# A change to a kernel

A Trainium2 kernel in raw Bass. Each change is traced through the code before it is run; then its result is given, and at the end why.

## The inputs

From the reference program:

~~~python
kernel_name = 'mk_prb_d1_jaxref_r8_938b06'
~~~

The reference program's inputs, by name, type and shape:

~~~text
L0_attn_x: float32 [16, 256, 128]
L0_attn_ln1_w: float32 [128]
L0_attn_ln1_b: float32 [128]
L0_attn_Wqk: float32 [32, 128]
L0_attn_bqk: float32 [32]
L0_attn_Wv: float32 [256, 128]
L0_attn_bv: float32 [256]
L0_attn_Wg: float32 [256, 128]
L0_attn_bg: float32 [256]
L0_attn_Wo: float32 [128, 256]
L0_attn_bo: float32 [128]
L0_attn_ln2_w: float32 [128]
L0_attn_ln2_b: float32 [128]
L0_attn_gamma: float32 [4, 32]
L0_attn_beta: float32 [4, 32]
L0_attn_pos_emb: float32 [65]
L0_ffn_W_r: float32 [128, 128]
L0_ffn_W_k: float32 [128, 128]
L0_ffn_W_v: float32 [128, 128]
L0_ffn_mu_r: float32 [128]
L0_ffn_mu_k: float32 [128]
~~~

## The kernel

This version passes the check below. Parts that the changes do not touch are left out, as marked.

~~~python
from contextlib import ExitStack
import concourse.bass as bass
from concourse import mybir
ALU = mybir.AluOpType
ACT = mybir.ActivationFunctionType
AXIS = mybir.AxisListType
F32 = mybir.dt.float32
BF16 = mybir.dt.bfloat16
F32R = mybir.dt.float32r
P = 128
SEQ = 256
D = 128
QK = 32
E = 256
EC = E // P
GROUP = 64
HG = P // GROUP
UNIT = 512
NB = UNIT // SEQ
NT = UNIT // P
NG = UNIT // GROUP
NX = 4
BLOCK = 32
HT = NT // 2
MAX_REL = 32
WARM = 13
EPS = 1e-5
W_QK, W_V, W_G, W_O, W_R, W_K, W_F = 0, 64, 320, 576, 832, 960, 1088
W_ALL = 1216
V_LN1W, V_LN1B, V_MUR, V_MUK, V_BG, V_BQK, V_HEADS = 0, 1, 2, 3, 4, 6, 7
V_ALL = 11
R_BV, R_BO, R_LN2W, R_LN2B = 0, 256, 384, 512
R_POS = R_ALL = 640
C_ID, C_ROPE, C_HEADEYE = 0, 128, 384
C_FLIP = C_ALL = 416
def block_kernel(nc, x, weights, vectors, rows, consts, out):
    tokens = x.shape[0] * x.shape[1]
    units = tokens // UNIT
    final = units - 1
    assert x.shape[1] == SEQ and tokens % UNIT == 0 and units >= NX
    x_units = x.rearrange("(u b) (t p) d -> u p (b t) d", b=NB, p=P)
    out_units = out.rearrange("(u b) (t p) d -> u p (b t) d", b=NB, p=P)
    ratio_rows = nc.dram_tensor("ratio_rows", (2, UNIT), F32, kind="Internal").ap()
    with ExitStack() as ctx:
        def sb(name, shape, dt=F32):
            return ctx.enter_context(nc.sbuf_tensor(name, shape, dt))
        def sem(name):
            return ctx.enter_context(nc.semaphore(name))
# ... lines 49 to 65 left out
        X = [sb(f"X{b}", [P, NT, D]) for b in range(NX)]
        st = sb("st", [P, NT, 6])
        mv = [sb(f"mv{p}", [P, NT, 2]) for p in range(2)]
        var = [sb(f"var{p}", [P, 2, NT]) for p in range(2)]
        rstd = [sb(f"rstd{p}", [P, 2, NT]) for p in range(2)]
        q_half = sb("q_half", [P, NT])
        q = sb("q", [P, BLOCK])
        qT = [sb(f"qT{p}", [P, BLOCK]) for p in range(2)]
        Q = [sb(f"Q{p}", [P, UNIT]) for p in range(2)]
        shift = sb("shift", [P, NT])
        xa = sb("xa", [P, NT, D])
        xhi = sb("xhi", [P, UNIT], F32R)
        xlo = sb("xlo", [P, UNIT], F32R)
        xnT = sb("xnT", [P, NB, SEQ + 1])
        step = sb("step", [P, NB, SEQ])
        xr = sb("xr", [P, NB, SEQ])
# ... lines 82 to 85 left out
        ffn = sb("ffn", [P, UNIT])
        xb = sb("xb", [P, NT, D])
        rest = sb("rest", [P, UNIT])
        s = sb("s", [2 * QK, UNIT])
        Z = sb("Z", [P, NB, SEQ])
# ... lines 91 to 95 left out
        g = [sb(f"g{p}", [P, EC, UNIT]) for p in range(2)]
        a1 = sb("a1", [P, NT, GROUP])
        a2 = sb("a2", [P, NT, P])
        kvs = sb("kvs", [3 * QK, NB, E], F32R)
        lqs = sb("lqs", [3 * QK, UNIT], F32R)
        gated = sb("gated", [P, EC, UNIT])
        st2 = sb("st2", [P, NT, 6])
        mv2 = sb("mv2", [P, NT, 2])
        var3 = sb("var3", [P, NT])
        rstd3 = sb("rstd3", [P, NT])
        o1 = sb("o1", [P, NT, D])
        Y = [sb(f"Y{p}", [P, NT, D]) for p in range(2)]
        ps = ctx.enter_context(nc.psum_tensor("ps", [P, 8, 512], F32))
# ... lines 109 to 119 left out
        p_last = [p_o, p_k]
        def p_xa(n):
            return ps[:, 5 if n == 0 else 3, :]
# ... lines 123 to 130 left out
        y_stored = [sem(f"y_stored{p}") for p in range(2)]
        setup_pool, idle_ready, heads_built = sem("setup_pool"), sem("idle_ready"), sem("heads_built")
# ... lines 133 to 135 left out
        sums_ready, means_ready, wo_ready = sem("sums_ready"), sem("means_ready"), sem("wo_ready")
        vbias_ready, obias_ready = sem("vbias_ready"), sem("obias_ready")
        first_rstd_ready = sem("first_rstd_ready")
        stats_ready, aggr_ready, var_ready = sem("stats_ready"), sem("aggr_ready"), sem("var_ready")
        rstd_ready, q_half_ready = sem("rstd_ready"), sem("q_half_ready")
        q_ready, qT_ready = sem("q_ready"), sem("qT_ready")
        shift_ready = sem("shift_ready")
        xa_ready, xaT_done = sem("xa_ready"), sem("xaT_done")
        xhi_ready, xlo_ready, xnT_ready = sem("xhi_ready"), sem("xlo_ready"), sem("xnT_ready")
        step_ready, mix_ready = sem("step_ready"), sem("mix_ready")
        qk_done, s_ready, Z_ready = sem("qk_done"), sem("s_ready"), sem("Z_ready")
        heads_done, lk_done = sem("heads_done"), sem("lk_done")
        heads_ready, lk_ready = sem("heads_ready"), sem("lk_ready")
# ... lines 149 to 151 left out
        r_done, rt_ready = sem("r_done"), sem("rt_ready")
        ffnv_done, ffn_ready = sem("ffnv_done"), sem("ffn_ready")
        xb_ready, rest_ready = sem("xb_ready"), sem("rest_ready")
        kv_done, kvh_ready, kv_ready = sem("kv_done"), sem("kvh_ready"), sem("kv_ready")
        lq_ready = sem("lq_ready")
        att_done, gated_ready, o_done = sem("att_done"), sem("gated_ready"), sem("o_done")
        stats3_ready, aggr3_ready, var3_ready, rstd3_ready, o1_ready, y_ready = (
            sem("stats3_ready"), sem("aggr3_ready"), sem("var3_ready"), sem("rstd3_ready"),
            sem("o1_ready"), sem("y_ready"))
        def wait_input(eng, n):
            if n == 0:
                for h in range(2):
                    eng.wait_ge(first_loaded[h], 16)
            else:
                eng.wait_ge(x_loaded[n % NX], 16 * (n // NX if n % NX == 0 else n // NX + 1))
        block = ctx.enter_context(nc.Block())
        @block.sync
        def _(sp):
            def load(n):
                if n >= NX:
                    sp.wait_ge(xa_ready, NT * (n - NX + 1))
                    sp.wait_ge(xb_ready, n - NX + 1)
                sp.dma_start(X[n % NX][:], x_units[n]).then_inc(x_loaded[n % NX], 16)
            def store_ratio(n):
                sp.wait_ge(qT_ready, n + 1)
                if n >= 2:
                    sp.wait_ge(q_loaded[n % 2], 16 * (n // 2))
                blocks = ratio_rows[n % 2].rearrange("(t b j) -> b t j", t=NT, j=BLOCK)
                for b in range(P // BLOCK):
                    sp.dma_start(blocks[b], qT[n % 2][b * BLOCK:b * BLOCK + NT, :]).then_inc(q_stored, 16)
            def spread_ratio(n):
                sp.wait_ge(q_stored, 16 * (P // BLOCK) * (n + 1))
                if n >= 2:
                    sp.wait_ge(xnT_ready, n - 1)
                sp.dma_start(Q[n % 2][:], ratio_rows[n % 2:n % 2 + 1, :].to_broadcast([P, UNIT])
                             ).then_inc(q_loaded[n % 2], 16)
            def store(n):
                sp.wait_ge(y_ready, NT * (n + 1))
                sp.dma_start(out_units[n], Y[n % 2][:]).then_inc(y_stored[n % 2], 16)
            sp.dma_start(X[0][:, 0:HT, :], x_units[0][:, 0:HT, :]).then_inc(first_loaded[0], 16)
            sp.dma_start(w[:, 0:W_O], weights[:, 0:W_O]).then_inc(w_loaded, 16)
            load(1)
            lower = consts[2 * QK:P, C_ROPE:C_ROPE + SEQ]
            sp.dma_start(Z[2 * QK:P, :, :], lower.unsqueeze(1).to_broadcast([P - 2 * QK, NB, SEQ])
                         ).then_inc(rope_loaded, 16)
            flip = consts[0:GROUP, C_FLIP:C_FLIP + GROUP]
            sp.dma_start(kb[GROUP:P, :].rearrange("p (c j) -> p c j", c=NG),
                         flip.unsqueeze(1).to_broadcast([GROUP, NG, GROUP])).then_inc(flip_loaded, 16)
            skewed = bass.AP(rows.tensor, R_POS, [[1, GROUP], [0, NG], [1, GROUP]])
            sp.dma_start(qb[GROUP:P, :].rearrange("p (c i) -> p c i", c=NG), skewed
                         ).then_inc(bias_loaded, 16)
            store_ratio(0)
            sp.dma_start(w[:, W_O:W_ALL], weights[:, W_O:W_ALL]).then_inc(w_rest_loaded, 16)
            spread_ratio(0)
            load(2)
            load(3)
            store_ratio(1)
            spread_ratio(1)
            for u in range(units):
                if u:
                    store(u - 1)
                if u + 2 < units:
                    store_ratio(u + 2)
                    spread_ratio(u + 2)
                if u + NX < units:
                    load(u + NX)
            for t in range(NT):
                sp.wait_ge(y_ready, NT * final + t + 1)
                sp.dma_start(out_units[final][:, t:t + 1, :], Y[final % 2][:, t:t + 1, :]
                             ).then_inc(y_stored[final % 2], 16)
            for p in range(2):
                stores = (units + 1 - p) // 2 + (NT - 1 if p == final % 2 else 0)
                sp.wait_ge(y_stored[p], 16 * stores)
        @block.gpsimd
        def _(pool):
            pool.memset(mhalf[:], -0.5).then_inc(setup_pool, 1)
            pool.memset(idle[:], 1.0).then_inc(idle_ready, 1)
            for b in range(NB):
                pool.memset(xnT[:, b, 0:1], 0.0).then_inc(setup_pool, 1)
            pool.memset(a2[:], 0.0).then_inc(setup_pool, 1)
            pool.memset(kb[0:QK, :], 0.0).then_inc(setup_pool, 1)
            pool.memset(q[:], 0.0).then_inc(setup_pool, 1)
            pool.wait_ge(idle_ready, 1)
            pool.wait_ge(setup_pool, 4 + NB)
            def rstds(n):
                pool.wait_ge(var_ready, 2 * (n + 1))
                if n >= 2:
                    pool.wait_ge(q_ready, n - 1)
                    pool.wait_ge(xa_ready, NT * (n - 1))
                pool.tensor_tensor(rstd[n % 2][:], var[n % 2][:], mhalf[:], ALU.pow).then_inc(rstd_ready, 1)
            def steps(n):
                pool.wait_ge(xnT_ready, n + 1)
                if n:
                    pool.wait_ge(mix_ready, 2 * n)
                pool.tensor_tensor(step[:], xnT[:, :, 1:SEQ + 1], xnT[:, :, 0:SEQ],
                                   ALU.subtract).then_inc(step_ready, 1)
            def rotary_inputs(n):
                pool.wait_ge(s_ready, n + 1)
                if n:
                    pool.wait_ge(heads_done, n)
                pool.tensor_tensor(Z[0:2 * QK, :, :], s[:].rearrange("p (b n) -> p b n", b=NB),
                                   rope[0:2 * QK, :].unsqueeze(1).to_broadcast([2 * QK, NB, SEQ]),
                                   ALU.mult).then_inc(Z_ready, 1)
            def low_queries(n, before, count):
                pool.wait_ge(before, count)
                pool.wait_ge(heads_ready, 3 * (n + 1))
                if n:
                    pool.wait_ge(att_done, EC * n)
                pool.tensor_tensor(lqs[QK:2 * QK, :], qb[0:QK, :], lqs[0:QK, :].bitcast(F32),
                                   ALU.subtract).then_inc(lq_ready, 1)
                pool.wait_ge(lq_ready, n + 1)
            def residuals(u):
                pool.wait_ge(row_loaded, 16)
                wait_input(pool, u)
                if u:
                    pool.wait_ge(rest_ready, u)
                pool.tensor_tensor(xb[:], X[u % NX][:], ln2b.unsqueeze(1).to_broadcast([P, NT, D]),
                                   ALU.add).then_inc(xb_ready, 1)
            def squares(u):
                pool.wait_ge(kr_ready, u + 1)
                if u:
                    pool.wait_ge(ffnv_done, u)
                pool.tensor_tensor(kact[:], kr[:], kr[:], ALU.mult).then_inc(kact_ready, 1)
            def rests(u):
                pool.wait_ge(ffn_ready, u + 1)
                pool.wait_ge(xb_ready, u + 1)
                if u:
                    pool.wait_ge(y_ready, NT * u)
                pool.tensor_tensor(rest[:], ffn[:], xb[:].rearrange("p t d -> p (t d)"),
                                   ALU.add).then_inc(rest_ready, 1)
            def rstd3s(u):
                pool.wait_ge(var3_ready, u + 1)
                if u:
                    pool.wait_ge(y_ready, NT * u)
                pool.tensor_tensor(rstd3[:], var3[:], mhalf[:, 0, :], ALU.pow).then_inc(rstd3_ready, 1)
            pool.wait_ge(var_ready, 2)
            for half, ready in ((1, first_rstd_ready), (0, rstd_ready)):
                pool.tensor_tensor(rstd[0][:, half, :], var[0][:, half, :], mhalf[:, half, :], ALU.pow
                                   ).then_inc(ready, 1)
            pool.wait_ge(cst_loaded, 16)
            pool.wait_ge(vec_loaded, 16)
            for h in range(4):
                pool.tensor_scalar(heads[:, h * QK:(h + 1) * QK], cst[:, C_HEADEYE:C_HEADEYE + QK],
                                   vec[:, V_HEADS + h:V_HEADS + h + 1], None, ALU.mult
                                   ).then_inc(heads_built, 1)
            rstds(1)
            steps(0)
            low_queries(0, step_ready, 1)
            for u in range(units):
                if u:
                    rstd3s(u - 1)
                residuals(u)
                if u + 2 < units:
                    rstds(u + 2)
                if u + 1 < units:
                    steps(u + 1)
                    rotary_inputs(u + 1)
                squares(u)
                if u + 1 < units:
                    low_queries(u + 1, kact_ready, u + 1)
                rests(u)
            for h in range(2):
                half = slice(h * HT, (h + 1) * HT)
                pool.wait_ge(var3_ready, final + h + 1)
                if h == 0:
                    pool.wait_ge(y_ready, NT * final)
                pool.tensor_tensor(rstd3[:, half], var3[:, half], mhalf[:, 0, half], ALU.pow
                                   ).then_inc(rstd3_ready, 1)
        @block.vector
        def _(dve):
            def stats(n):
                if n:
                    wait_input(dve, n)
                for t in range(NT):
                    if n == 0 and t % HT == 0:
                        dve.wait_ge(first_loaded[t // HT], 16)
                    dve.bn_stats(st[:, t, :], X[n % NX][:, t, :]).then_inc(stats_ready, 1)
                dve.wait_ge(stats_ready, NT * (n + 1))
                for t in range(NT):
                    dve.bn_aggr(mv[n % 2][:, t, :], st[:, t, :]).then_inc(aggr_ready, 1)
                dve.wait_ge(aggr_ready, NT * (n + 1))
                if n >= 2:
                    dve.wait_ge(rstd_ready, n - 1)
                dve.tensor_scalar(var[n % 2][:, 0, :], mv[n % 2][:, :, 1], EPS, None, ALU.add
                                  ).then_inc(var_ready, 1)
                dve.tensor_scalar(var[n % 2][:, 1, :], mv[n % 2][:, :, 1], 1.0 + EPS, EPS * EPS, ALU.mult,
                                  ALU.add).then_inc(var_ready, 1)
            def normalize_first():
                dve.wait_ge(first_rstd_ready, 1)
                for t in range(NT):
                    dve.tensor_scalar(xa[:, t, :], X[0][:, t, :], mv[0][:, t, 0:1],
                                      rstd[0][:, 1, t:t + 1], ALU.subtract, ALU.mult
                                      ).then_inc(xa_ready, 1)
            def shifts(n):
                dve.wait_ge(rstd_ready, n + 1)
                dve.wait_ge(xa_ready, NT * n)
                dve.scalar_tensor_tensor(out=shift[:], in0=mv[n % 2][:, :, 0], scalar=-1.0,
                                         in1=rstd[n % 2][:, 1, :], op0=ALU.mult, op1=ALU.mult
                                         ).then_inc(shift_ready, 1)
            def ratios(n):
                dve.wait_ge(rstd_ready, n + 1)
                if n:
                    dve.wait_ge(q_ready, n)
                else:
                    dve.wait_ge(setup_pool, 4 + NB)
                dve.tensor_tensor(q_half[:], rstd[n % 2][:, 0, :], var[n % 2][:, 1, :], ALU.mult
                                  ).then_inc(q_half_ready, 1)
                dve.wait_ge(q_half_ready, n + 1)
                if n:
                    dve.wait_ge(qT_ready, n)
                dve.tensor_tensor(q[:, 0:NT], q_half[:], rstd[n % 2][:, 1, :], ALU.mult
                                  ).then_inc(q_ready, 1)
                dve.wait_ge(q_ready, n + 1)
                if n >= 2:
                    dve.wait_ge(q_stored, 16 * (P // BLOCK) * (n - 1))
                dve.transpose(qT[n % 2][:], q[:]).then_inc(qT_ready, 1)
            def low_part(n):
                dve.wait_ge(xhi_ready, n + 1)
                if n:
                    dve.wait_ge(v_done, 2 * n)
                dve.tensor_tensor(xlo[:], p_xa(n), xhi[:].bitcast(F32), ALU.subtract
                                  ).then_inc(xlo_ready, 1)
            def rescale(n):
                dve.wait_ge(q_loaded[n % 2], 16 * (n // 2 + 1))
                dve.wait_ge(xhi_ready, n + 1)
                if n:
                    dve.wait_ge(mix_ready, 2 * n)
                else:
                    dve.wait_ge(setup_pool, 1 + NB)
                dve.tensor_tensor(xnT[:, :, 1:SEQ + 1], p_xa(n).rearrange("p (b n) -> p b n", b=NB),
                                  Q[n % 2][:].rearrange("p (b n) -> p b n", b=NB), ALU.mult
                                  ).then_inc(xnT_ready, 1)
            def mix(n):
                dve.wait_ge(step_ready, n + 1)
                if n:
                    dve.wait_ge(k_done, n)
                dve.scalar_tensor_tensor(out=xk[:], in0=step[:], scalar=vec[:, V_MUK:V_MUK + 1],
                                         in1=xnT[:, :, 0:SEQ], op0=ALU.mult, op1=ALU.add
                                         ).then_inc(mix_ready, 1)
                if n:
                    dve.wait_ge(r_done, n)
                dve.scalar_tensor_tensor(out=xr[:], in0=step[:], scalar=vec[:, V_MUR:V_MUR + 1],
                                         in1=xnT[:, :, 0:SEQ], op0=ALU.mult, op1=ALU.add
                                         ).then_inc(mix_ready, 1)
            def linear_keys(u):
                dve.wait_ge(lk_done, u + 1)
                if u:
                    dve.wait_ge(kv_done, u)
                dve.tensor_copy(lk[:].rearrange("p t d -> p (t d)"), p_lk[:, 0:NT * QK]
                                ).then_inc(lk_ready, 1)
            def low_kv(u):
                for b in range(NB):
                    dve.wait_ge(kvh_ready, NB * u + b + 1)
                    dve.scalar_tensor_tensor(out=kvs[2 * QK:3 * QK, b, :],
                                             in0=p_kv[2 * b * QK:(2 * b + 1) * QK, 0:E],
                                             scalar=1.0 / SEQ, in1=kvs[0:QK, b, :].bitcast(F32),
                                             op0=ALU.mult, op1=ALU.subtract).then_inc(kv_ready, 1)
            def gate(u):
                dve.wait_ge(g_ready, EC * (u + 1))
                if u:
                    dve.wait_ge(o_done, u)
                for c in range(EC):
                    dve.wait_ge(att_done, EC * u + c + 1)
                    dve.tensor_tensor(gated[:, c, :], p_att[:, c, :], g[u % 2][:, c, :], ALU.mult
                                      ).then_inc(gated_ready, 1)
            def feed_forward(u):
                dve.wait_ge(rt_ready, u + 1)
                if u:
                    dve.wait_ge(rest_ready, u)
                dve.wait_ge(ffnv_done, u + 1)
                dve.scalar_tensor_tensor(out=ffn[:], in0=rt[:], scalar=1.0, in1=p_ffn,
                                         op0=ALU.add, op1=ALU.mult).then_inc(ffn_ready, 1)
            def out_norm(u):
                dve.wait_ge(o_done, u + 1)
                for t in range(NT):
                    dve.bn_stats(st2[:, t, :], p_o[:, t * D:(t + 1) * D]).then_inc(stats3_ready, 1)
                dve.wait_ge(stats3_ready, NT * (u + 1))
                for t in range(NT):
                    dve.bn_aggr(mv2[:, t, :], st2[:, t, :]).then_inc(aggr3_ready, 1)
                dve.wait_ge(aggr3_ready, NT * (u + 1))
                if u:
                    dve.wait_ge(rstd3_ready, u)
                dve.tensor_scalar(var3[:], mv2[:, :, 1], EPS, None, ALU.add).then_inc(var3_ready, 1)
                dve.tensor_tensor(o1[:], p_o.rearrange("p (t d) -> p t d", t=NT),
                                  ln2w.unsqueeze(1).to_broadcast([P, NT, D]), ALU.mult
                                  ).then_inc(o1_ready, 1)
            def normalized(u, t):
                dve.scalar_tensor_tensor(out=Y[u % 2][:, t, :], in0=o1[:, t, :],
                                         scalar=rstd3[:, t:t + 1], in1=rest[:, t * D:(t + 1) * D],
                                         op0=ALU.mult, op1=ALU.add).then_inc(y_ready, 1)
            def output(u):
                dve.wait_ge(o1_ready, u + 1)
                dve.wait_ge(rest_ready, u + 1)
                if u >= 2:
                    dve.wait_ge(y_stored[u % 2], 16 * (u // 2))
                dve.wait_ge(rstd3_ready, u + 1)
                for t in range(NT):
                    normalized(u, t)
            def split_weights():
                dve.wait_ge(w_split, 1)
                dve.scalar_tensor_tensor(out=wlo[:], in0=w[:, 0:W_O], scalar=vec[:, V_LN1W:V_LN1W + 1],
                                         in1=whi[:].bitcast(F32), op0=ALU.mult, op1=ALU.subtract
                                         ).then_inc(w_split, 1)
            def wide_columns():
                dve.tensor_scalar(ln1b_wide[:], cst[:, C_ID:C_ID + P], 0.0,
                                  vec[:, V_LN1B:V_LN1B + 1], ALU.mult, ALU.add).then_inc(ln1b_ready, 1)
            def setup_biases():
                dve.wait_ge(pbias_done, 1)
                dve.tensor_tensor(pbias[:], vec[:, V_BG:V_BG + EC + 1], p_column,
                                  ALU.add).then_inc(pbias_ready, 1)
                dve.wait_ge(row_done, 1)
                dve.wait_ge(row_loaded, 16)
                dve.tensor_tensor(row[:, R_BV:R_BV + E], row[:, R_BV:R_BV + E], p_row,
                                  ALU.add).then_inc(row_ready, 1)
            def centre_output():
                dve.wait_ge(w_rest_loaded, 16)
                dve.tensor_scalar(wf[:], w[:, W_F:W_F + D], 0.5, None, ALU.mult).then_inc(wf_ready, 1)
                dve.tensor_reduce(wo_sum[:], w[:, W_O:W_O + EC * D].rearrange("p (c d) -> p c d", c=EC),
                                  AXIS.X, ALU.add).then_inc(sums_ready, 1)
                dve.tensor_reduce(bo_sum[:], row[:, R_BO:R_BO + D], AXIS.X, ALU.add).then_inc(sums_ready, 1)
                dve.wait_ge(sums_ready, 2)
                dve.tensor_scalar(wo_sum[:], wo_sum[:], 1.0 / D, None, ALU.mult).then_inc(means_ready, 1)
                dve.tensor_scalar(bo_sum[:], bo_sum[:], 1.0 / D, None, ALU.mult).then_inc(means_ready, 1)
                dve.wait_ge(means_ready, 2)
                for c in range(EC):
                    dve.tensor_scalar(wo[:, c, :], w[:, W_O + c * D:W_O + (c + 1) * D],
                                      wo_sum[:, c:c + 1], None, ALU.subtract).then_inc(wo_ready, 1)
                dve.tensor_scalar(bo[:], row[:, R_BO:R_BO + D], bo_sum[:, 0:1], None, ALU.subtract
                                  ).then_inc(wo_ready, 1)
            stats(0)
            normalize_first()
            ratios(0)
            dve.wait_ge(cst_loaded, 16)
            dve.wait_ge(vec_loaded, 16)
            wide_columns()
            split_weights()
            low_part(0)
            setup_biases()
            dve.wait_ge(s_ready, 1)
            dve.tensor_tensor(Z[0:2 * QK, :, :], s[:].rearrange("p (b n) -> p b n", b=NB),
                              rope[0:2 * QK, :].unsqueeze(1).to_broadcast([2 * QK, NB, SEQ]),
                              ALU.mult).then_inc(Z_ready, 1)
            stats(1)
            rescale(0)
            shifts(1)
            ratios(1)
            mix(0)
            centre_output()
            for u in range(units):
                if u:
                    out_norm(u - 1)
                linear_keys(u)
                if u + 2 < units:
                    stats(u + 2)
                if u + 1 < units:
                    low_part(u + 1)
                    rescale(u + 1)
                if u:
                    output(u - 1)
                low_kv(u)
                if u + 2 < units:
                    shifts(u + 2)
                    ratios(u + 2)
                if u + 1 < units:
                    mix(u + 1)
                    gate(u)
                    feed_forward(u)
            u = final
            dve.wait_ge(g_ready, EC * (u + 1))
            dve.wait_ge(o_done, u)
            dve.wait_ge(att_done, EC * (u + 1))
            for b in range(NB):
                at = slice(b * SEQ, (b + 1) * SEQ)
                for c in range(EC):
                    dve.tensor_tensor(gated[:, c, at], p_att[:, c, at], g[u % 2][:, c, at], ALU.mult
                                      ).then_inc(gated_ready, 1)
            feed_forward(u)
            for h in range(2):
                half = slice(h * HT, (h + 1) * HT)
                dve.wait_ge(o_done, u + h + 1)
                for t in range(h * HT, (h + 1) * HT):
                    dve.bn_stats(st2[:, t, :], p_last[h][:, t * D:(t + 1) * D]).then_inc(stats3_ready, 1)
                dve.wait_ge(stats3_ready, NT * u + (h + 1) * HT)
                for t in range(h * HT, (h + 1) * HT):
                    dve.bn_aggr(mv2[:, t, :], st2[:, t, :]).then_inc(aggr3_ready, 1)
                dve.wait_ge(aggr3_ready, NT * u + (h + 1) * HT)
                dve.tensor_scalar(var3[:, half], mv2[:, half, 1], EPS, None, ALU.add).then_inc(var3_ready, 1)
                dve.tensor_tensor(o1[:, half, :],
                                  p_last[h][:, h * HT * D:(h + 1) * HT * D].rearrange("p (t d) -> p t d", t=HT),
                                  ln2w.unsqueeze(1).to_broadcast([P, HT, D]), ALU.mult).then_inc(o1_ready, 1)
            dve.wait_ge(rest_ready, units)
            if u >= 2:
                dve.wait_ge(y_stored[u % 2], 16 * (u // 2))
            for t in range(NT):
                if t % HT == 0:
                    dve.wait_ge(rstd3_ready, u + t // HT + 1)
                    dve.wait_ge(o1_ready, u + t // HT + 1)
                normalized(u, t)
        @block.scalar
        def _(act):
            def normalize(n):
                act.wait_ge(shift_ready, n)
                act.wait_ge(xaT_done, n)
                for t in range(NT):
                    act.activation(xa[:, t, :], X[n % NX][:, t, :], ACT.Identity,
                                   bias=shift[:, t:t + 1], scale=rstd[n % 2][:, 1, t:t + 1]
                                   ).then_inc(xa_ready, 1)
            def high_part(n):
                act.wait_ge(xaT_done, n + 1)
                if n:
                    act.wait_ge(v_done, 2 * n)
                act.activation(xhi[:], p_xa(n), ACT.Identity).then_inc(xhi_ready, 1)
            def silu_qk(n):
                act.wait_ge(qk_done, n + 1)
                if n:
                    act.wait_ge(Z_ready, n)
                act.activation(s[:], p_qk[0:2 * QK, :], ACT.Silu, bias=pbias[0:2 * QK, EC:EC + 1]
                               ).then_inc(s_ready, 1)
            def move_heads(n):
                act.wait_ge(heads_done, n + 1)
                if n == 0:
                    act.activation(kb[QK:2 * QK, :], p_heads[2 * QK:3 * QK, :], ACT.Identity
                                   ).then_inc(k_copied, 16)
                else:
                    act.wait_ge(lk_done, n)
                    act.wait_ge(k_copied, 16 * n)
                act.activation(kl[2 * QK:P, :], p_heads[2 * QK:P, :], ACT.Identity).then_inc(heads_ready, 1)
                if n:
                    act.wait_ge(lq_ready, n)
                    act.wait_ge(scores_done, n)
                act.activation(qb[0:2 * QK, :], p_heads[0:2 * QK, :], ACT.Identity).then_inc(heads_ready, 1)
                if n:
                    act.wait_ge(heads_ready, 3 * n + 1)
                    act.dma_start(kb[QK:2 * QK, :], kl[2 * QK:3 * QK, :]).then_inc(k_copied, 16)
                if n:
                    act.wait_ge(att_done, EC * n)
                act.activation(lqs[0:QK, :], p_heads[0:QK, :], ACT.Identity).then_inc(heads_ready, 1)
            def copy_queries(n):
                act.wait_ge(heads_ready, 3 * (n + 1))
                act.dma_start(lqs[2 * QK:3 * QK, :].bitcast(F32), lqs[0:QK, :].bitcast(F32)
                              ).then_inc(lq_copied, 16)
            def silu_gate(n):
                for c in range(EC):
                    act.wait_ge(g_done, EC * n + c + 1)
                    if n >= 2:
                        act.wait_ge(gated_ready, EC * (n - 1))
                    act.activation(g[n % 2][:, c, :], p_g[:, c, :], ACT.Silu, bias=pbias[:, c:c + 1]
                                   ).then_inc(g_ready, 1)
                    if c == 0:
                        copy_queries(n)
            def value_biases(n):
                for h in range(2):
                    if n:
                        act.wait_ge(gated_ready, EC * (n - 1) + h + 1)
                    act.activation(p_v[:, h, :].rearrange("p (t e) -> p t e", t=2),
                                   row[:, R_BV:R_BV + E].unsqueeze(1).to_broadcast([P, 2, E]),
                                   ACT.Identity).then_inc(vbias_ready, 1)
            def silu_values(u):
                for h in range(2):
                    act.wait_ge(v_done, 2 * u + h + 1)
                    if u:
                        act.wait_ge(att_done, EC * u)
                    act.activation(v[:, 2 * h:2 * h + 2, :].rearrange("p t e -> p (t e)"),
                                   p_v[:, h, :], ACT.Silu).then_inc(v_ready, 1)
            def scores_relu(u):
                act.wait_ge(scores_done, u + 1)
                act.activation(a1[:].rearrange("p t i -> p (t i)"), p_scores[:, 0:NT * GROUP], ACT.Relu,
                               scale=1.0 / GROUP).then_inc(a1_ready, 1)
            def scores_square(u):
                act.wait_ge(a1_ready, u + 1)
                if u:
                    act.wait_ge(att_done, EC * u)
                else:
                    act.wait_ge(setup_pool, 4 + NB)
                for h in range(HG):
                    at = slice(h * GROUP, (h + 1) * GROUP)
                    act.activation(a2[at, :, at], a1[at, :, :], ACT.Square).then_inc(a2_ready, 1)
            def keys_relu(u):
                act.wait_ge(k_done, u + 1)
                if u:
                    act.wait_ge(kact_ready, u)
                act.activation(kr[:], p_k, ACT.Relu).then_inc(kr_ready, 1)
            def sigmoid(u):
                act.wait_ge(r_done, u + 1)
                if u:
                    act.wait_ge(ffn_ready, u)
                act.activation(rt[:], p_r, ACT.Tanh, scale=0.5).then_inc(rt_ready, 1)
            def high_kv(u):
                act.wait_ge(kv_done, u + 1)
                if u:
                    act.wait_ge(att_done, EC * u)
                for b in range(NB):
                    act.activation(kvs[0:2 * QK, b, :], p_kv[2 * b * QK:2 * (b + 1) * QK, 0:E],
                                   ACT.Identity, scale=1.0 / SEQ).then_inc(kvh_ready, 1)
            def output_bias(u, banks):
# ... lines 647 to 650 left out
                for h, bank in enumerate(banks):
                    if bank is p_k:
                        act.wait_ge(kr_ready, u + 1)
                    act.activation(bank[:, h * share * D:(h + 1) * share * D].rearrange(
                                       "p (t d) -> p t d", t=share),
                                   bo[:].unsqueeze(1).to_broadcast([P, share, D]),
                                   ACT.Identity).then_inc(obias_ready, 1)
            act.dma_start(X[0][:, HT:NT, :], x_units[0][:, HT:NT, :]).then_inc(first_loaded[1], 16)
            act.dma_start(vec[:], vectors).then_inc(vec_loaded, 16)
            act.dma_start(cst[:], consts[:, 0:C_ALL]).then_inc(cst_loaded, 16)
            act.wait_ge(setup_pool, 1)
            act.activation(table[:], mhalf[:, 0, 0:1], ACT.Silu)
            act.dma_start(row[:], rows[0:R_ALL].unsqueeze(0).to_broadcast([P, R_ALL])).then_inc(row_loaded, 16)
# ... lines 664 to 687 left out
                    normalize(u + 2)
                output_bias(u, [p_o] if u < final else p_last)
                if u + 1 < units:
                    move_heads(u + 1)
                    silu_gate(u + 1)
                    value_biases(u + 1)
        @block.tensor
        def _(pe):
            def tile(t):
                return slice(t * P, (t + 1) * P)
            def warm_up():
                pe.wait_ge(idle_ready, 1)
                for i in range(WARM):
                    pe.matmul(ps[:, (0, 1, 6)[i % 3], :], idle[:],
                              idle[:].unsqueeze(1).to_broadcast([P, NT, P]), start=True, stop=True)
            def column_products():
                pe.wait_ge(vec_loaded, 16)
                pe.wait_ge(w_loaded, 16)
                b = vec[:, V_LN1B:V_LN1B + 1]
                for c in range(EC + 1):
                    at = W_G + c * P if c < EC else W_QK
                    last = pe.matmul(p_column[:, c:c + 1], w[:, at:at + P], b, start=True, stop=True)
                last.then_inc(pbias_done, 1)
            def row_product():
                pe.wait_ge(ln1b_ready, 1)
                pe.wait_ge(pbias_ready, 1)
                pe.matmul(p_row, ln1b_wide[:], w[:, W_V:W_V + E], start=True, stop=True
                          ).then_inc(row_done, 1)
            def transposes(n):
                if n:
                    pe.wait_ge(g_ready, EC * n - 1)
                for t in range(NT):
                    pe.wait_ge(xa_ready, NT * n + t + 1)
                    last = pe.transpose(p_xa(n)[:, tile(t)], xa[:, t, :], ident)
                last.then_inc(xaT_done, 1)
            def project(n, dst, at):
                pe.matmul(dst, whi[:, at:at + P], xhi[:], start=True, stop=False)
                pe.matmul(dst, wlo[:, at:at + P], xhi[:], start=False, stop=False)
                pe.wait_ge(xlo_ready, n + 1)
                return pe.matmul(dst, whi[:, at:at + P], xlo[:], start=False, stop=True)
            def project_qk(n):
                pe.wait_ge(xhi_ready, n + 1)
                if n:
                    pe.wait_ge(a1_ready, n)
                project(n, p_qk, W_QK).then_inc(qk_done, 1)
            def project_gate(n):
                if n:
                    pe.wait_ge(xnT_ready, n + 1)
                    pe.wait_ge(kr_ready, n)
                for c in range(EC):
                    project(n, p_g[:, c, :], W_G + c * P).then_inc(g_done, 1)
            def rotary_heads(n):
                if n:
                    pe.wait_ge(kv_ready, NB * n)
                else:
                    pe.wait_ge(heads_built, 4)
                    pe.wait_ge(rope_loaded, 16)
                    pe.wait_ge(row_ready, 1)
                pe.wait_ge(Z_ready, n + 1)
                pe.matmul(p_heads, heads[:], Z[:].rearrange("p b n -> p (b n)"), start=True, stop=True
                          ).then_inc(heads_done, 1)
# ... lines 749 to 773 left out
            def linear_keys(u):
                pe.wait_ge(heads_ready, 3 * (u + 1))
                for t in range(NT):
                    last = pe.transpose(p_lk[:, t * QK:(t + 1) * QK], kl[3 * QK:P, tile(t)],
                                        cst[3 * QK:P, C_ID + 3 * QK:C_ID + P])
                last.then_inc(lk_done, 1)
            def mix_keys(u):
                pe.wait_ge(w_rest_loaded, 16)
                pe.wait_ge(g_ready, EC * (u + 1))
                pe.wait_ge(mix_ready, 2 * u + 1)
                pe.matmul(p_k, w[:, W_K:W_K + D], xk[:].rearrange("p b n -> p (b n)"),
                          start=True, stop=True).then_inc(k_done, 1)
            def receptance(u):
                if u:
                    pe.wait_ge(ffn_ready, u)
                else:
                    pe.wait_ge(xnT_ready, 1)
                pe.wait_ge(mix_ready, 2 * (u + 1))
                for t in range(NT):
                    last = pe.matmul(p_r[:, tile(t)], xr[:].rearrange("p b n -> p (b n)")[:, tile(t)],
                                     w[:, W_R:W_R + D], start=True, stop=True)
                last.then_inc(r_done, 1)
            def keys_by_values(u):
                pe.wait_ge(v_ready, 2 * (u + 1))
                pe.wait_ge(lk_ready, u + 1)
                for t in range(2):
                    for b in range(NB):
                        for r in (2 * b, 2 * b + 1):
                            last = pe.matmul(p_kv[r * QK:(r + 1) * QK, 0:E], lk[:, 2 * b + t, :],
                                             v[:, 2 * b + t, :], start=(t == 0), stop=(t == 1))
                last.then_inc(kv_done, 1)
            def quadratic(u):
                pe.wait_ge(a2_ready, HG * (u + 1))
                for c in range(EC):
                    for t in range(NT):
                        pe.matmul(p_att[:, c, tile(t)], v[:, t, c * P:(c + 1) * P], a2[:, t, :],
                                  start=(t == 0), stop=False, skip_group_check=True)
            def linear(u):
                pe.wait_ge(lq_ready, u + 1)
                pe.wait_ge(lq_copied, 16 * (u + 1))
                pe.wait_ge(kv_ready, NB * (u + 1))
                for c in range(EC):
                    for b in range(NB):
                        last = pe.matmul(p_att[:, c, b * SEQ:(b + 1) * SEQ], kvs[:, b, c * P:(c + 1) * P],
                                         lqs[:, b * SEQ:(b + 1) * SEQ], start=False, stop=True,
                                         skip_group_check=True)
                    last.then_inc(att_done, 1)
            def mix_values(u):
                pe.wait_ge(wf_ready, 1)
                pe.wait_ge(rt_ready, u + 1)
                pe.wait_ge(kact_ready, u + 1)
                for t in range(NT):
                    last = pe.matmul(p_ffn[:, tile(t)], kact[:, tile(t)], wf[:], start=True, stop=True)
                last.then_inc(ffnv_done, 1)
            def project_output(u, banks):
                pe.wait_ge(wo_ready, EC + 1)
                share = NT // len(banks)
                for h, bank in enumerate(banks):
                    pe.wait_ge(obias_ready, u + h + 1)
                    pe.wait_ge(gated_ready, EC * (u + 1 + h))
                    for t in range(h * share, (h + 1) * share):
                        for c in range(EC):
                            last = pe.matmul(bank[:, tile(t)], gated[:, c, tile(t)], wo[:, c, :],
                                             start=False, stop=(c == EC - 1), skip_group_check=True)
                    last.then_inc(o_done, 1)
# ... lines 839 to 867 left out
def constants():
    import numpy as np
    half = QK // 2
# ... lines 871 to 877 left out
    c[:, C_HEADEYE:C_HEADEYE + QK] = np.tile(np.eye(QK), (4, 1))
    c[0:GROUP, C_FLIP:C_FLIP + GROUP] = GROUP * np.eye(GROUP)[::-1]
    return c
def kernel(L0_attn_x, L0_attn_ln1_w, L0_attn_ln1_b, L0_attn_Wqk, L0_attn_bqk, L0_attn_Wv, L0_attn_bv,
# ... lines 882 to 887 left out
    half = QK // 2
# ... lines 889 to 911 left out
    args = {name: nc.dram_tensor(f"in_{name}", a.shape, mybir.dt.from_np(a.dtype),
                                 kind="ExternalInput").ap() for name, a in ins.items()}
    out = nc.dram_tensor("out_y", x.shape, F32, kind="ExternalOutput").ap()
# ... lines 915 to 918 left out
~~~

## The check

Each version is built for the chip and then run in the instruction-level simulator with its race detector on. The run must end, and the outputs must be finite and agree with the reference within bounds. A version can fail by a data race, a semaphore race, a deadlock, NaN or inf, wrong values, a read of memory that it has not written, or a refusal by the build. The simulator fills memory that was never written with NaN and refuses most reads of bytes that still belong to an earlier tile.

## Change 1, to the kernel above

~~~diff
--- before.py
+++ after.py
@@ -72,6 +72,7 @@
         q = sb("q", [P, BLOCK])
         qT = [sb(f"qT{p}", [P, BLOCK]) for p in range(2)]
         Q = [sb(f"Q{p}", [P, UNIT]) for p in range(2)]
+        minus = [sb(f"minus{p}", [P, NT]) for p in range(2)]
         shift = sb("shift", [P, NT])
         xa = sb("xa", [P, NT, D])
         xhi = sb("xhi", [P, UNIT], F32R)
@@ -99,6 +100,8 @@
         kvs = sb("kvs", [3 * QK, NB, E], F32R)
         lqs = sb("lqs", [3 * QK, UNIT], F32R)
         gated = sb("gated", [P, EC, UNIT])
+        squared = sb("squared", [P, D])
+        power = sb("power", [P, NT])
         st2 = sb("st2", [P, NT, 6])
         mv2 = sb("mv2", [P, NT, 2])
         var3 = sb("var3", [P, NT])
@@ -139,7 +142,7 @@
         stats_ready, aggr_ready, var_ready = sem("stats_ready"), sem("aggr_ready"), sem("var_ready")
         rstd_ready, q_half_ready = sem("rstd_ready"), sem("q_half_ready")
         q_ready, qT_ready = sem("q_ready"), sem("qT_ready")
-        shift_ready = sem("shift_ready")
+        minus_ready, shift_ready = sem("minus_ready"), sem("shift_ready")
         xa_ready, xaT_done = sem("xa_ready"), sem("xaT_done")
         xhi_ready, xlo_ready, xnT_ready = sem("xhi_ready"), sem("xlo_ready"), sem("xnT_ready")
         step_ready, mix_ready = sem("step_ready"), sem("mix_ready")
@@ -155,6 +158,7 @@
         kv_done, kvh_ready, kv_ready = sem("kv_done"), sem("kvh_ready"), sem("kv_ready")
         lq_ready = sem("lq_ready")
         att_done, gated_ready, o_done = sem("att_done"), sem("gated_ready"), sem("o_done")
+        power_ready = sem("power_ready")
         stats3_ready, aggr3_ready, var3_ready, rstd3_ready, o1_ready, y_ready = (
             sem("stats3_ready"), sem("aggr3_ready"), sem("var3_ready"), sem("rstd3_ready"),
             sem("o1_ready"), sem("y_ready"))
@@ -164,6 +168,10 @@
                     eng.wait_ge(first_loaded[h], 16)
             else:
                 eng.wait_ge(x_loaded[n % NX], 16 * (n // NX if n % NX == 0 else n // NX + 1))
+        def store_tile(eng, t):
+            eng.wait_ge(y_ready, NT * final + t + 1)
+            eng.dma_start(out_units[final][:, t:t + 1, :], Y[final % 2][:, t:t + 1, :]
+                          ).then_inc(y_stored[final % 2], 16)
         block = ctx.enter_context(nc.Block())
         @block.sync
         def _(sp):
@@ -215,10 +223,8 @@
                     spread_ratio(u + 2)
                 if u + NX < units:
                     load(u + NX)
-            for t in range(NT):
-                sp.wait_ge(y_ready, NT * final + t + 1)
-                sp.dma_start(out_units[final][:, t:t + 1, :], Y[final % 2][:, t:t + 1, :]
-                             ).then_inc(y_stored[final % 2], 16)
+            for t in range(0, NT, 2):
+                store_tile(sp, t)
             for p in range(2):
                 stores = (units + 1 - p) // 2 + (NT - 1 if p == final % 2 else 0)
                 sp.wait_ge(y_stored[p], 16 * stores)
@@ -239,6 +245,25 @@
                     pool.wait_ge(q_ready, n - 1)
                     pool.wait_ge(xa_ready, NT * (n - 1))
                 pool.tensor_tensor(rstd[n % 2][:], var[n % 2][:], mhalf[:], ALU.pow).then_inc(rstd_ready, 1)
+            def shifts(n):
+                pool.wait_ge(rstd_ready, n + 1)
+                if n >= 2:
+                    pool.wait_ge(xa_ready, NT * n)
+                pool.wait_ge(minus_ready, n + 1)
+                pool.tensor_tensor(shift[:], minus[n % 2][:], rstd[n % 2][:, 1, :], ALU.mult
+                                   ).then_inc(shift_ready, 1)
+            def half_ratios(n):
+                pool.wait_ge(rstd_ready, n + 1)
+                if n:
+                    pool.wait_ge(q_ready, n)
+                pool.tensor_tensor(q_half[:], rstd[n % 2][:, 0, :], var[n % 2][:, 1, :], ALU.mult
+                                   ).then_inc(q_half_ready, 1)
+            def ratios(n):
+                pool.wait_ge(q_half_ready, n + 1)
+                if n:
+                    pool.wait_ge(qT_ready, n)
+                pool.tensor_tensor(q[:, 0:NT], q_half[:], rstd[n % 2][:, 1, :], ALU.mult
+                                   ).then_inc(q_ready, 1)
             def steps(n):
                 pool.wait_ge(xnT_ready, n + 1)
                 if n:
@@ -288,6 +313,8 @@
             for half, ready in ((1, first_rstd_ready), (0, rstd_ready)):
                 pool.tensor_tensor(rstd[0][:, half, :], var[0][:, half, :], mhalf[:, half, :], ALU.pow
                                    ).then_inc(ready, 1)
+            half_ratios(0)
+            ratios(0)
             pool.wait_ge(cst_loaded, 16)
             pool.wait_ge(vec_loaded, 16)
             for h in range(4):
@@ -295,6 +322,9 @@
                                    vec[:, V_HEADS + h:V_HEADS + h + 1], None, ALU.mult
                                    ).then_inc(heads_built, 1)
             rstds(1)
+            shifts(1)
+            half_ratios(1)
+            ratios(1)
             steps(0)
             low_queries(0, step_ready, 1)
             for u in range(units):
@@ -305,16 +335,26 @@
                     rstds(u + 2)
                 if u + 1 < units:
                     steps(u + 1)
+                if u + 2 < units:
+                    shifts(u + 2)
+                    half_ratios(u + 2)
+                if u + 1 < units:
                     rotary_inputs(u + 1)
+                if u + 2 < units:
+                    ratios(u + 2)
                 squares(u)
                 if u + 1 < units:
                     low_queries(u + 1, kact_ready, u + 1)
-                rests(u)
+                    rests(u)
+            pool.wait_ge(ffn_ready, units)
+            pool.wait_ge(xb_ready, units)
+            pool.wait_ge(y_ready, NT * final)
             for h in range(2):
                 half = slice(h * HT, (h + 1) * HT)
+                wide = slice(h * HT * D, (h + 1) * HT * D)
+                pool.tensor_tensor(rest[:, wide], ffn[:, wide], xb[:, half, :].rearrange("p t d -> p (t d)"),
+                                   ALU.add).then_inc(rest_ready, 1)
                 pool.wait_ge(var3_ready, final + h + 1)
-                if h == 0:
-                    pool.wait_ge(y_ready, NT * final)
                 pool.tensor_tensor(rstd3[:, half], var3[:, half], mhalf[:, 0, half], ALU.pow
                                    ).then_inc(rstd3_ready, 1)
         @block.vector
@@ -331,36 +371,22 @@
                     dve.bn_aggr(mv[n % 2][:, t, :], st[:, t, :]).then_inc(aggr_ready, 1)
                 dve.wait_ge(aggr_ready, NT * (n + 1))
                 if n >= 2:
-                    dve.wait_ge(rstd_ready, n - 1)
+                    dve.wait_ge(q_ready, n - 1)
                 dve.tensor_scalar(var[n % 2][:, 0, :], mv[n % 2][:, :, 1], EPS, None, ALU.add
                                   ).then_inc(var_ready, 1)
                 dve.tensor_scalar(var[n % 2][:, 1, :], mv[n % 2][:, :, 1], 1.0 + EPS, EPS * EPS, ALU.mult,
                                   ALU.add).then_inc(var_ready, 1)
+                if n >= 3:
+                    dve.wait_ge(shift_ready, n - 2)
+                dve.tensor_scalar(minus[n % 2][:], mv[n % 2][:, :, 0], -1.0, None, ALU.mult
+                                  ).then_inc(minus_ready, 1)
             def normalize_first():
                 dve.wait_ge(first_rstd_ready, 1)
                 for t in range(NT):
                     dve.tensor_scalar(xa[:, t, :], X[0][:, t, :], mv[0][:, t, 0:1],
                                       rstd[0][:, 1, t:t + 1], ALU.subtract, ALU.mult
                                       ).then_inc(xa_ready, 1)
-            def shifts(n):
-                dve.wait_ge(rstd_ready, n + 1)
-                dve.wait_ge(xa_ready, NT * n)
-                dve.scalar_tensor_tensor(out=shift[:], in0=mv[n % 2][:, :, 0], scalar=-1.0,
-                                         in1=rstd[n % 2][:, 1, :], op0=ALU.mult, op1=ALU.mult
-                                         ).then_inc(shift_ready, 1)
-            def ratios(n):
-                dve.wait_ge(rstd_ready, n + 1)
-                if n:
-                    dve.wait_ge(q_ready, n)
-                else:
-                    dve.wait_ge(setup_pool, 4 + NB)
-                dve.tensor_tensor(q_half[:], rstd[n % 2][:, 0, :], var[n % 2][:, 1, :], ALU.mult
-                                  ).then_inc(q_half_ready, 1)
-                dve.wait_ge(q_half_ready, n + 1)
-                if n:
-                    dve.wait_ge(qT_ready, n)
-                dve.tensor_tensor(q[:, 0:NT], q_half[:], rstd[n % 2][:, 1, :], ALU.mult
-                                  ).then_inc(q_ready, 1)
+            def flip_ratios(n):
                 dve.wait_ge(q_ready, n + 1)
                 if n >= 2:
                     dve.wait_ge(q_stored, 16 * (P // BLOCK) * (n - 1))
@@ -480,7 +506,7 @@
                                   ).then_inc(wo_ready, 1)
             stats(0)
             normalize_first()
-            ratios(0)
+            flip_ratios(0)
             dve.wait_ge(cst_loaded, 16)
             dve.wait_ge(vec_loaded, 16)
             wide_columns()
@@ -493,27 +519,25 @@
                               ALU.mult).then_inc(Z_ready, 1)
             stats(1)
             rescale(0)
-            shifts(1)
-            ratios(1)
+            flip_ratios(1)
             mix(0)
             centre_output()
             for u in range(units):
+                if u + 2 < units:
+                    stats(u + 2)
                 if u:
                     out_norm(u - 1)
                 linear_keys(u)
-                if u + 2 < units:
-                    stats(u + 2)
                 if u + 1 < units:
                     low_part(u + 1)
                     rescale(u + 1)
                 if u:
                     output(u - 1)
                 low_kv(u)
-                if u + 2 < units:
-                    shifts(u + 2)
-                    ratios(u + 2)
                 if u + 1 < units:
                     mix(u + 1)
+                    if u + 2 < units:
+                        flip_ratios(u + 2)
                     gate(u)
                     feed_forward(u)
             u = final
@@ -528,24 +552,21 @@
             feed_forward(u)
             for h in range(2):
                 half = slice(h * HT, (h + 1) * HT)
-                dve.wait_ge(o_done, u + h + 1)
-                for t in range(h * HT, (h + 1) * HT):
-                    dve.bn_stats(st2[:, t, :], p_last[h][:, t * D:(t + 1) * D]).then_inc(stats3_ready, 1)
-                dve.wait_ge(stats3_ready, NT * u + (h + 1) * HT)
-                for t in range(h * HT, (h + 1) * HT):
-                    dve.bn_aggr(mv2[:, t, :], st2[:, t, :]).then_inc(aggr3_ready, 1)
-                dve.wait_ge(aggr3_ready, NT * u + (h + 1) * HT)
-                dve.tensor_scalar(var3[:, half], mv2[:, half, 1], EPS, None, ALU.add).then_inc(var3_ready, 1)
+                dve.wait_ge(power_ready, (h + 1) * HT)
+                if h == 0:
+                    dve.wait_ge(rstd3_ready, u)
+                dve.tensor_scalar(var3[:, half], power[:, half], 1.0 / D, EPS, ALU.mult, ALU.add
+                                  ).then_inc(var3_ready, 1)
                 dve.tensor_tensor(o1[:, half, :],
                                   p_last[h][:, h * HT * D:(h + 1) * HT * D].rearrange("p (t d) -> p t d", t=HT),
                                   ln2w.unsqueeze(1).to_broadcast([P, HT, D]), ALU.mult).then_inc(o1_ready, 1)
-            dve.wait_ge(rest_ready, units)
             if u >= 2:
                 dve.wait_ge(y_stored[u % 2], 16 * (u // 2))
             for t in range(NT):
                 if t % HT == 0:
                     dve.wait_ge(rstd3_ready, u + t // HT + 1)
                     dve.wait_ge(o1_ready, u + t // HT + 1)
+                    dve.wait_ge(rest_ready, u + t // HT + 1)
                 normalized(u, t)
         @block.scalar
         def _(act):
@@ -691,6 +712,16 @@
                     move_heads(u + 1)
                     silu_gate(u + 1)
                     value_biases(u + 1)
+            for t in range(NT):
+                h = t // HT
+                if t % HT == 0:
+                    act.wait_ge(o_done, units + h)
+                if t:
+                    act.wait_ge(power_ready, t)
+                act.activation(squared[:], p_last[h][:, t * D:(t + 1) * D], ACT.Square,
+                               accum_out=power[:, t:t + 1]).then_inc(power_ready, 1)
+            for t in range(1, NT, 2):
+                store_tile(act, t)
         @block.tensor
         def _(pe):
             def tile(t):
~~~

### Trace

1. Hunks in order.
- New buffers `minus[0..1]` [P,4], `squared` [P,128], `power` [P,4]. New semaphores `minus_ready`, `power_ready`.
- `store_tile(eng, t)` is a helper. SP stores tiles 0 and 2 of the last unit.
- Pool gains `shifts`, `half_ratios`, `ratios`, called in the prologue for 0 and 1 and in the loop for u+2.
- Pool's last `rests` is split into two halves, interleaved with the two `rstd3` halves.
- DVE `stats` waits on `q_ready` instead of `rstd_ready` and writes `minus`. DVE keeps only the transpose (`flip_ratios`). `stats(u+2)` moves to the top of the loop, and `flip_ratios(u+2)` goes between `mix` and `gate`.
- The DVE tail loses `bn_stats`/`bn_aggr` and takes `var3` from `power`. The `rest_ready` wait becomes one per half.
- ACT gains four Square activations over `p_last`, and the stores of tiles 1 and 3.

2. Space and legality. Growth is 2·16 + 512 + 16 = 560 bytes per partition and two semaphores, small against the visible buffers of about 2 KiB each. The new Pool operands (`minus`, `rstd`, `var`, `q_half`, `q`, `shift`, `rest`, `ffn`, `xb`) all lie in SBUF. The Square reads PSUM on ACT, which the Trainium skill allows, and its accumulator output sums along the free dimension.

3. `var` reuse. `stats(n)` overwrites `var[n%2]`, whose readers are now `rstds(n-2)` and `half_ratios(n-2)`, both on Pool. DVE waits `q_ready >= n-1`, and `ratios(n-2)` raises it to n-1 after waiting `q_half_ready >= n-1`. For n=2, `q_ready >= 1` follows `half_ratios(0)`. For n=4, `q_ready >= 3` follows `half_ratios(2)`. Closed by the new wait.

4. `minus` reuse. `stats(n)` overwrites what `shifts(n-2)` read. `shifts(1)` brings `shift_ready` to 1, so `shifts(n-2)` brings it to n-2, the value waited for when n >= 3. At n=2 the old content is `minus(0)`, which no one reads because `shifts(0)` is never called. The reader waits `minus_ready >= n+1`, raised once per `stats`.

5. `rstd` in the prologue. Pool writes half 1 with `first_rstd_ready`, then half 0 with `rstd_ready`. Does `ratios(0)` read half 1 without a wait on its semaphore? `half_ratios(0)` waits `rstd_ready >= 1`, the completion of the later instruction. The Trainium skill describes each Q7 core as strict FIFO and says that an instruction completes only when all eight cores are done. Completion of the half-0 instruction therefore implies that each core finished its half-1 share. The skill's stale-read warning concerns partitions written by another core. Here every instruction works on the same partitions, and a completion wait stands between.

6. `rstd` reuse. `rstds(n)` waits `q_ready >= n-1`, so both ratio reads are done, and `xa_ready >= 4(n-1)`, so `normalize(n-2)` is done. That normalization waited on `shift_ready`, so `shifts(n-2)` is done too.

7. `q`, `q_half`, `qT`, `shift`. The removed DVE waits included `setup_pool >= 4 + NB` for the memset of `q`. Pool itself waits that count before `ratios(0)`, so `flip_ratios(0)` reads initialized columns after `q_ready >= 1`. `ratios(n)` waits `qT_ready >= n` before overwriting `q`. `half_ratios(n)` waits `q_ready >= n` before overwriting `q_half`. `shifts(n)` waits `xa_ready >= 4n` from n=2 on, and at n=1 `shift` has had no reader. `normalize(n)` waits `shift_ready >= n`, and through Pool's `minus_ready` wait that also covers the load of X.

8. Prologue progress. DVE: `stats(0)`, `normalize_first`, `flip_ratios(0)`; Pool supplies `q_ready` 1 before it needs anything else from DVE. Then `stats(1)` supplies `var_ready` 4 and `minus_ready` 2, so Pool runs `rstds(1)`, `shifts(1)`, `half_ratios(1)`, `ratios(1)` with `qT_ready` already 1. DVE runs `rescale(0)`, `flip_ratios(1)`, `mix(0)`; Pool's `steps(0)` follows `ratios(1)`. No cycle here.

9. Steady loop: does `flip_ratios(u+2)`, now before `gate(u)`, close a cycle? It needs `ratios(u+2)`, which follows `rotary_inputs(u+1)` on Pool, which needs `s_ready >= u+2` from `silu_qk(u+1)`. The ACT middle (664 to 687) and the PE loop are left out. The visible end of the ACT loop puts `output_bias(u)` before `move_heads(u+1)`, with no `silu_qk` between them. `move_heads(u+1)` needs `heads_done`, hence `Z_ready`, hence `silu_qk(u+1)`. So `silu_qk(u+1)` is issued before `output_bias(u)`. PE's `project_output(u)` waits `obias_ready >= u+1`, so `project_qk(u+1)` cannot lie behind it in a kernel that runs. That removes the visible route from `s_ready(u+2)` back to `gate(u)`; `value_biases(u+1)`, which waits on `gated_ready`, is later still.

10. `shifts(u+2)` on Pool follows `steps(u+1)`, so it needs `rescale(u+1)`, which DVE issues before `low_kv(u)`. Before the change, `shifts` came after `low_kv(u)` on DVE, so `normalize(u+2)` depends on less DVE work than it did.

11. `stats(u+2)` at the top of DVE iteration u. It needs `q_ready >= u+1` and, from u=1, `shift_ready >= u`. At u=0 and u=1 the prologue supplies them; at u=2 Pool iteration 0 supplied `ratios(2)` and `shifts(2)`. Its load was issued in SP iteration u-2 or the prologue, after stores that belong to earlier DVE iterations. No wait points forward.

12. Tail, Pool. `rests` runs for u < final, so `rest_ready` stands at final. Then `ffn_ready >= units`, `xb_ready >= units` and `y_ready >= NT * final` precede both half writes of `rest` and `rstd3`, covering the inputs of `rest` and the old readers of both. The halves raise `rest_ready` to final+1 and final+2. DVE waits `rest_ready, u + t // HT + 1`: final+1 at t=0 and final+2 at t=2. `feed_forward(final)` needs only `rest_ready >= final`.

13. Tail, ACT and DVE. `o_done` reaches units after bank 0 and units+1 after bank 1, matching `act.wait_ge(o_done, units + h)`. ACT squares t=0,1 from `p_o`; DVE waits `power_ready >= 2` before reading `p_o`, while ACT moves to `p_k`. For h=1, DVE waits for 4. So could two engines meet in one bank? At each moment the two readers use different banks, and PE has finished with a bank before ACT starts on it. The dropped DVE `o_done` wait is inherited through `power_ready`. `squared` is rewritten only after `wait_ge(power_ready, t)`.

14. Values. `wo` and `bo` have their mean over D subtracted, so each output row has mean zero up to rounding and the sum of squares times 1/128 is the variance that `bn_aggr` gave. `EPS` is added in the same instruction. `var3` is rewritten after `rstd3_ready >= final`, so `rstd3s(final-1)` has read it.

15. Last stores. SP and ACT both raise `y_stored[final % 2]`. The only later wait is SP's, on the full total, with NT-1 extra for four tile stores, so no partial mix can meet it. DVE's earlier wait of 16·(u//2) precedes every `normalized(final, t)`, hence every tile store. Each store waits `y_ready` for its own tile.

16. Weighing. No fault emerges from the printed lines. The riskiest new access is the tail's sharing of `p_last` between ACT and DVE, closed by `dve.wait_ge(power_ready, (h + 1) * HT)`. The riskiest order is `flip_ratios(u+2)` before `gate(u)`, which the placement of `output_bias(u)` keeps free of a visible cycle, though parts of the PE and ACT loops are unseen. The forecast is a pass.

Verdict before the run: it passes the check (chance of passing: 86 in 100).

### Result

The version passed the check. It also gave the right result on a Trainium2 chip.

## Why change 1 passed

A near version was refused by the build:

~~~text
ValueError: I-188: Engine Pool is invalid for TensorScalarPtr instruction. Must be DVE. A scalar_tensor_tensor runs only on the Vector engine (DVE), and the compiler refuses the program. Use nc.vector.scalar_tensor_tensor
  line 941, in kernel: block_kernel(nc, out=out, **args)
  line 230, in block_kernel: @block.gpsimd
  line 324, in _: shifts(1)
  line 251, in shifts: pool.scalar_tensor_tensor(out=shift[:], in0=mv[n % 2][:, :, 0], scalar=-1.0,
~~~

From that version to this one:

~~~diff
--- before.py
+++ after.py
@@ -73,4 +73,5 @@
         qT = [sb(f"qT{p}", [P, BLOCK]) for p in range(2)]
         Q = [sb(f"Q{p}", [P, UNIT]) for p in range(2)]
+        minus = [sb(f"minus{p}", [P, NT]) for p in range(2)]
         shift = sb("shift", [P, NT])
         xa = sb("xa", [P, NT, D])
@@ -142,5 +143,5 @@
         rstd_ready, q_half_ready = sem("rstd_ready"), sem("q_half_ready")
         q_ready, qT_ready = sem("q_ready"), sem("qT_ready")
-        shift_ready = sem("shift_ready")
+        minus_ready, shift_ready = sem("minus_ready"), sem("shift_ready")
         xa_ready, xaT_done = sem("xa_ready"), sem("xaT_done")
         xhi_ready, xlo_ready, xnT_ready = sem("xhi_ready"), sem("xlo_ready"), sem("xnT_ready")
@@ -249,7 +250,7 @@
                 if n >= 2:
                     pool.wait_ge(xa_ready, NT * n)
-                pool.scalar_tensor_tensor(out=shift[:], in0=mv[n % 2][:, :, 0], scalar=-1.0,
-                                          in1=rstd[n % 2][:, 1, :], op0=ALU.mult, op1=ALU.mult
-                                          ).then_inc(shift_ready, 1)
+                pool.wait_ge(minus_ready, n + 1)
+                pool.tensor_tensor(shift[:], minus[n % 2][:], rstd[n % 2][:, 1, :], ALU.mult
+                                   ).then_inc(shift_ready, 1)
             def half_ratios(n):
                 pool.wait_ge(rstd_ready, n + 1)
@@ -371,9 +372,13 @@
                 dve.wait_ge(aggr_ready, NT * (n + 1))
                 if n >= 2:
-                    dve.wait_ge(rstd_ready, n - 1)
+                    dve.wait_ge(q_ready, n - 1)
                 dve.tensor_scalar(var[n % 2][:, 0, :], mv[n % 2][:, :, 1], EPS, None, ALU.add
                                   ).then_inc(var_ready, 1)
                 dve.tensor_scalar(var[n % 2][:, 1, :], mv[n % 2][:, :, 1], 1.0 + EPS, EPS * EPS, ALU.mult,
                                   ALU.add).then_inc(var_ready, 1)
+                if n >= 3:
+                    dve.wait_ge(shift_ready, n - 2)
+                dve.tensor_scalar(minus[n % 2][:], mv[n % 2][:, :, 0], -1.0, None, ALU.mult
+                                  ).then_inc(minus_ready, 1)
             def normalize_first():
                 dve.wait_ge(first_rstd_ready, 1)
~~~

The change moves the shift computation from DVE to Pool. It was most likely to break on which engine may run the instruction. The near version kept the fused form there, `pool.scalar_tensor_tensor(out=shift[:], in0=mv[n % 2][:, :, 0], scalar=-1.0,`, and the build refused it: "A scalar_tensor_tensor runs only on the Vector engine (DVE)". The message points at that call, reached from `shifts(1)`. That rule comes from the message.

This version splits the product. DVE negates the mean with `dve.tensor_scalar(minus[n % 2][:], mv[n % 2][:, :, 0], -1.0, None, ALU.mult`. Pool then issues only `pool.tensor_tensor(shift[:], minus[n % 2][:], rstd[n % 2][:, 1, :], ALU.mult`, a form that Pool already runs in `steps` and `squares`.

The new handoff has two waits, and both are printed:
- `pool.wait_ge(minus_ready, n + 1)` comes before the read.
- `dve.wait_ge(shift_ready, n - 2)` comes before the overwrite, for n >= 3. At n = 2 the slot holds `minus` of unit 0, which nothing reads, because `shifts(0)` is never called.

The read of `var` that feeds `q_half` moved from DVE to Pool, into `half_ratios`, and `dve.wait_ge(q_ready, n - 1)` covers it; the near version still waited on `rstd_ready` there, but the build refused it before any run could test that wait. No run shows what dropping any of these waits would do (not run).

The trace in hindsight. The forecast was right. Steps 3, 4 and 7 decide the synchronization. Step 2 is incomplete on the real risk: it checks that the Pool operands lie in SBUF, but not that the opcode is allowed on Pool, which is where the near version failed.

Step 6 is false at n = 2: "That normalization waited on `shift_ready`". Unit 0 is normalized by `normalize_first`, which waits `first_rstd_ready`, and `shifts(0)` does not exist. The words hold from n = 3, and the conclusion stands. Step 1 is inexact in the same place: the prologue calls `half_ratios` and `ratios` for 0 and 1, but `shifts` only for 1, as step 4 says.

Step 9 rests on left-out ACT and PE lines. Step 13 rests on the left-out bank definitions of `p_o` and `p_k`, and step 14 in part on `output_bias`. The passing run settles the deadlock doubt of step 9 for the simulated schedule.

To carry over. When arithmetic moves from DVE to Pool, check each opcode, not only its operands' memory: the build refuses `scalar_tensor_tensor` on Pool. If it is split through a new buffer, check the wait before its read and the one before its reuse.
